# Key and query projection rebuilt on four column groups: high and low weight products kept apart in PSUM, remainders added on VectorE, duplicate rows copied on GpSimd, chunk order rearranged

A Trainium2 kernel in raw Bass, reviewed for correctness before it was run.

## The reference

~~~python
import numpy as np
import jax
import jax.numpy as jnp
def _softmax(x, axis=-1):
    return jax.nn.softmax(x, axis=axis)
def _gelu(x):
    return jax.nn.gelu(x, approximate=True)
def _silu(x):
    return jax.nn.silu(x)
def _sigmoid(x):
    return jax.nn.sigmoid(x)
def _layernorm(x, axis=-1, eps=1e-5):
    m = jnp.mean(x, axis=axis, keepdims=True)
    v = jnp.var(x, axis=axis, keepdims=True)
    return (x - m) / jnp.sqrt(v + eps)
def _scatter_add(tgt, idx, src, axis=0):
    return tgt.at[idx].add(src)
def _segment_sum(src, seg, n):
    return jax.ops.segment_sum(src, seg, n)
kernel_name = 'mk_conv_seq_d1_conv_nchw256_136b67'
def setup_inputs(seed: int = 0):
    np.random.seed(seed)
    _w = jnp.asarray
    def _rec_inputs():
        import jax
        import jax.numpy as jnp
        _gk = jax.random.key(seed)
        x = -0.0002928 + 1 * jax.random.normal(jax.random.fold_in(_gk, 1), (4, 256, 64, 64), jnp.float32)
        return x
    x = _rec_inputs()
    def _L0_conv_setup():
        import jax, jax.numpy as jnp
        import numpy as np
        B, C, H, W = (4, 256, 64, 64)
        CK = C // 8
        key = jax.random.key(seed)
        ks = jax.random.split(key, 9)
        s = 0.02
        return {'x': jax.random.normal(ks[0], (B, C, H, W), dtype=jnp.float32), 'Wq': jax.random.normal(ks[1], (CK, C), dtype=jnp.float32) * s, 'bq': jnp.zeros((CK,), dtype=jnp.float32), 'Wk': jax.random.normal(ks[2], (CK, C), dtype=jnp.float32) * s, 'bk': jnp.zeros((CK,), dtype=jnp.float32), 'Wv': jax.random.normal(ks[3], (C, C), dtype=jnp.float32) * s, 'bv': jnp.zeros((C,), dtype=jnp.float32), 'gamma': jnp.asarray(0.01, dtype=jnp.float32), 'Wf': jax.random.normal(ks[4], (C, 2 * C), dtype=jnp.float32) * s, 'bf': jnp.zeros((C,), dtype=jnp.float32)}
    _L0_conv_all = _L0_conv_setup()
    _L0_conv_in = {k: v for k, v in _L0_conv_all.items() if k in ('Wq', 'bq', 'Wk', 'bk', 'Wv', 'bv', 'gamma', 'Wf', 'bf', )}
    del _L0_conv_all
    return {
        "x": x,
        "L0_conv_Wq": _L0_conv_in["Wq"],
        "L0_conv_bq": _L0_conv_in["bq"],
        "L0_conv_Wk": _L0_conv_in["Wk"],
        "L0_conv_bk": _L0_conv_in["bk"],
        "L0_conv_Wv": _L0_conv_in["Wv"],
        "L0_conv_bv": _L0_conv_in["bv"],
        "L0_conv_gamma": _L0_conv_in["gamma"],
        "L0_conv_Wf": _L0_conv_in["Wf"],
        "L0_conv_bf": _L0_conv_in["bf"],
    }
def reference(x, L0_conv_Wq, L0_conv_bq, L0_conv_Wk, L0_conv_bk, L0_conv_Wv, L0_conv_bv, L0_conv_gamma, L0_conv_Wf, L0_conv_bf):
    import jax
    import jax.numpy as jnp
    def _L0_conv_ref(x, Wq, bq, Wk, bk, Wv, bv, gamma, Wf, bf):
        import jax, jax.numpy as jnp
        import numpy as np
        B, C, H, W = (4, 256, 64, 64)
        CK = C // 8
        b, c, h, w = x.shape
        n = h * w
        xf = x.reshape(b, c, n)
        q = jnp.einsum('oc,bcn->bon', Wq, xf) + bq[None, :, None]
        k = jnp.einsum('oc,bcn->bon', Wk, xf) + bk[None, :, None]
        v = jnp.einsum('oc,bcn->bon', Wv, xf) + bv[None, :, None]
        d_k = q.shape[1]
        att = jnp.einsum('bdi,bdj->bij', q, k) / jnp.sqrt(jnp.asarray(d_k, x.dtype))
        att = jax.nn.softmax(att, axis=-1)
        out = jnp.einsum('bcj,bij->bci', v, att).reshape(b, c, h, w)
        out = gamma * out
        cat = jnp.concatenate([out, x], axis=1)
        fused = jnp.einsum('oc,bchw->bohw', Wf, cat) + bf[None, :, None, None]
        return fused
    def _gn(v, G=32, eps=1e-5):
        B_, C_, H_, W_ = v.shape
        g = v.reshape(B_, G, C_ // G, H_, W_)
        m = jnp.mean(g, axis=(2, 3, 4), keepdims=True)
        s = jnp.var(g, axis=(2, 3, 4), keepdims=True)
        return ((g - m) / jnp.sqrt(s + eps)).reshape(v.shape)
    def _ln_c(v, eps=1e-6):
        m = jnp.mean(v, axis=1, keepdims=True)
        s = jnp.var(v, axis=1, keepdims=True)
        return (v - m) / jnp.sqrt(s + eps)
    def _ln_t(v, eps=1e-5):
        m = jnp.mean(v, axis=-1, keepdims=True)
        s = jnp.var(v, axis=-1, keepdims=True)
        return (v - m) / jnp.sqrt(s + eps)
    def _to_tokens(v):
        B_, C_, H_, W_ = v.shape
        return v.reshape(B_, C_, H_ * W_).transpose(0, 2, 1)
    def _from_tokens(t, like):
        B_, C_, H_, W_ = like.shape
        return t.transpose(0, 2, 1).reshape(B_, C_, H_, W_)
    x = _L0_conv_ref(x, L0_conv_Wq, L0_conv_bq, L0_conv_Wk, L0_conv_bk, L0_conv_Wv, L0_conv_bv, L0_conv_gamma, L0_conv_Wf, L0_conv_bf)
    return x
_drawn_inputs = setup_inputs
def setup_inputs(seed=0):
    import zlib
    import numpy as np
    out = dict(_drawn_inputs(seed))
    spreads = {'L0_conv_bq': (0.0, 2.0),
     'L0_conv_bk': (0.0, 2.0),
     'L0_conv_bv': (0.0, 2.0),
     'L0_conv_bf': (0.0, 0.1)}
    factors = {'L0_conv_Wq': 25.934, 'L0_conv_Wk': 25.584, 'L0_conv_Wv': 25.517}
    for name, (base, spread) in spreads.items():
        noise = np.random.default_rng([zlib.crc32(name.encode()), seed]).standard_normal(out[name].shape)
        drawn = base * np.exp(spread * noise) if base else spread * noise
        out[name] = jnp.asarray(drawn.astype(out[name].dtype))
    for name, factor in factors.items():
        out[name] = (out[name] * factor).astype(out[name].dtype)
    return out
~~~

## The kernel before

This version passed the check below.

Parts that the change does not touch are left out, as marked.

~~~python
import concourse.bass as bass
from concourse import mybir
from contextlib import ExitStack
F32 = mybir.dt.float32
F32R = mybir.dt.float32r
ALU = mybir.AluOpType
ACT = mybir.ActivationFunctionType
AX_X = mybir.AxisListType.X
P = 128
W = 512
def attention_conv(nc, x, wkqT, wv, wf1T, wf2T, vectors, out):
    IMAGES, C_IN, N = x.shape
    CK = wkqT.shape[1] // 2
    VECTORS = vectors.shape[1]
    KT = C_IN // P
    CHUNKS = N // W
    JT = N // P
    JC = W // P
    I = 256
    BLOCKS = N // I
    IT = I // P
    JQ = 4
    QUADS = JT // JQ
    STEPS = BLOCKS * QUADS
    SLOTS = 12
    AHEAD = 12
    HALVES = 2 * STEPS
    BANKS = 4
    CV = C_IN + 2
    OUTS = 3
    R3 = 3 * CK
    SQ = 32
    GROUPS = P // SQ
    CT = C_IN // SQ
    LANDED = 16 * GROUPS
    SCALE = float(CK) ** -0.5
    assert C_IN == KT * P == 2 * P and R3 == 96 and CHUNKS == 8 and BLOCKS == 16 and QUADS == 8 and OUTS == 3
    BETWEEN = {2: 8, 3: 9, 4: 10, 5: 11}
    MADE = {q: k for k, q in enumerate((0, 1, 8, 2, 9, 3, 10, 4, 11, 5, 6, 7))}
    USES = [len(range(r, BLOCKS, OUTS)) for r in range(OUTS)]
    x_v = x.rearrange("b (k p) n -> b p k n", p=P)
    out_v = out.rearrange("b (c q) n -> b q c n", q=SQ)
    conv_d = nc.dram_tensor("conv_d", (IMAGES, C_IN, N), F32, kind="Internal").ap()
    conv_v = conv_d.rearrange("b (k p) n -> b p k n", p=P)
    conv_q = conv_d.rearrange("b (c q) n -> b q c n", q=SQ)
    with ExitStack() as ctx:
        def sb(name, shape, dt):
            return ctx.enter_context(nc.sbuf_tensor(name, shape, dt))
        def sem(name):
            return ctx.enter_context(nc.semaphore(name))
# ... lines 51 to 67 left out
        top_over = sb("top_over", [P // 2, I // 32], F32)
        top_half = sb("top_half", [P // 2, I // 32], F32)
        top_all = sb("top_all", [P, I // 32], F32)
        inv = sb("inv", [P, IT], F32)
        ident = sb("ident", [P, P], F32)
        wvf_hi = sb("wvf_hi", [P, KT, C_IN], F32R)
        wvf_lo = sb("wvf_lo", [P, KT, C_IN], F32R)
        wf2_hi = sb("wf2_hi", [P, KT, C_IN], F32R)
        wf2_lo = sb("wf2_lo", [P, KT, C_IN], F32R)
        wkq_hi = sb("wkq_hi", [P, KT, 4, CK], F32R)
        wkq_lo = sb("wkq_lo", [P, KT, 4, CK], F32R)
        bkkqq = sb("bkkqq", [P, 1], F32)
        vec = sb("vec", [P, VECTORS], F32)
        bias = sb("bias", [P, KT], F32)
        bv_c, bf_c, gam = vec[:, 0:KT], vec[:, KT:2 * KT], vec[:, 2 * KT:2 * KT + 1]
        bkq = vec[:, 2 * KT + 1:2 * KT + 2]
        wv_raw = raw[:, 8, 0:2]
        wf1_raw = raw[:, 8, 2:4]
        wf2_raw = raw[:, 9, 0:2]
        wkq_raw = raw[:, 9, 2, 0:KT * 2 * CK].rearrange("p (k n) -> p k n", k=KT)
        wkq_twice = raw[:, 9, 2, 0:KT * 2 * CK].rearrange("p (u c) -> p u c", c=CK).unsqueeze(2).broadcast_to(
            (P, KT * 2, 2, CK))
        ps_s = ctx.enter_context(nc.psum_tensor("ps_s", [P, BANKS, 2, I], F32))
        ps_p = ctx.enter_context(nc.psum_tensor("ps_p", [P, 2, W], F32))
        ps_o = ctx.enter_context(nc.psum_tensor("ps_o", [P, 2, W], F32))
        wkq_loaded, wvf_loaded, wf2_loaded = sem("wkq_loaded"), sem("wvf_loaded"), sem("wf2_loaded")
        vec_loaded = sem("vec_loaded")
        wkq_hi_done, wf2_hi_done, wvf_hi_done = sem("wkq_hi_done"), sem("wf2_hi_done"), sem("wvf_hi_done")
        wkq_split, wf2_split, wvf_split = sem("wkq_split"), sem("wf2_split"), sem("wvf_split")
        wvf_ready, id_zeroed, id_made, ones_done = sem("wvf_ready"), sem("id_zeroed"), sem("id_made"), sem("ones_done")
        x_loaded = [sem(f"x_loaded{i}") for i in range(2)]
        x_hi_done, x_split = sem("x_hi_done"), sem("x_split")
        kq_ready, bkq_spread = sem("kq_ready"), sem("bkq_spread")
        k_hi_done, q_hi_done, k_out, q_out = sem("k_hi_done"), sem("q_hi_done"), sem("k_out"), sem("q_out")
        conv_ready, conv_done = sem("conv_ready"), sem("conv_done")
        conv_stored = [sem(f"conv_stored{i}") for i in range(2)]
        v_ready, v_hi_done, v_free = sem("v_ready"), sem("v_hi_done"), sem("v_free")
        s_ready, raw_done, max_done = sem("s_ready"), sem("raw_done"), sem("max_done")
        top_j_done, top_t_done, top_group_done = sem("top_j_done"), sem("top_t_done"), sem("top_group_done")
        half_over, half_done, quarter_over = sem("half_over"), sem("half_done"), sem("quarter_over")
        quarter_done, half_filled, top_all_done = sem("quarter_done"), sem("half_filled"), sem("top_all_done")
        m_done, sub0_half, sub0_done, hi0_half = sem("m_done"), sem("sub0_half"), sem("sub0_done"), sem("hi0_half")
        sub_done, hi_done, p_done, lo_done, pv_done = (
            sem("sub_done"), sem("hi_done"), sem("p_done"), sem("lo_done"), sem("pv_done"))
        o_half_ready = sem("o_half_ready")
        inv_done, o_scaled, o_turned, finished = sem("inv_done"), sem("o_scaled"), sem("o_turned"), sem("finished")
        half_turned, half_finished = sem("half_turned"), sem("half_finished")
        conv_loaded = [sem(f"conv_loaded{i}") for i in range(OUTS)]
        stored = [sem(f"stored{i}") for i in range(OUTS)]
        def span(c):
            return slice(c * W, (c + 1) * W)
        def snap(eng, value):
            return value if isinstance(value, int) else eng.snap(value)
        def store_piece(queue, b, n, i, g):
# ... lines 122 to 144 left out
        def _(sp):
# ... lines 146 to 148 left out
            def store_conv(b, c):
                for ot in range(KT):
                    sp.wait_ge(conv_done, b * (2 * CHUNKS) + (2 * c + ot + 1))
                    sp.dma_start(conv_v[bass.ds(b, 1), :, ot, span(c)].rearrange("b p n -> p (b n)"),
                                 conv_st[:, ot]).then_inc(conv_stored[ot], 16)
# ... lines 154 to 161 left out
            def store(b, n):
                sp.wait_ge(finished, b * BLOCKS + (n + 1))
                for i in range(IT):
                    for g in range(GROUPS):
# ... lines 166 to 171 left out
            def project_image(b):
                for c in range(CHUNKS):
                    if c + 2 < CHUNKS:
                        sp.wait_ge(x_split, b * CHUNKS + (c + 1))
                        load_x(b, c + 2)
                    store_conv(b, c)
            def attend_image(b, last_image):
                if not last_image:
                    for c in range(2):
                        sp.wait_ge(x_split, b * CHUNKS + (CHUNKS - 1 + c))
                        load_x(b + 1, c)
                for i in range(2):
                    sp.wait_ge(conv_stored[i], b * (16 * CHUNKS) + 16 * CHUNKS)
                for n in range(OUTS):
                    load_conv(b, n)
# ... lines 187 to 209 left out
        def _(pe):
            def fold_weights():
# ... lines 212 to 217 left out
                for ot in range(KT):
                    for k in range(KT):
                        last = nc.tensor.matmul(ps_s[:, 0, ot, 0:1], wf1_raw[:, k, ot * P:(ot + 1) * P], bv_c[:, k:k + 1],
                                                start=(k == 0), stop=(k == KT - 1))
                last.then_inc(wvf_ready, 1)
            def warm_up():
                pe.wait_ge(id_made, 1)
                for _ in range(12):
                    nc.tensor.matmul(ps_s[:, 0, 0, 0:P], ident[:], ident[:], start=True, stop=True)
            def product3(dst, a_hi, a_lo, b_hi, b_lo, halfway=None, hi_first=False):
                terms = [(a, b, k) for k in range(KT) for a, b in ((a_hi, b_hi), (a_hi, b_lo), (a_lo, b_hi))]
                if hi_first:
# ... lines 230 to 235 left out
                return last
            def x_hi(c):
                return hi[:, c % 2].rearrange("p (k n) -> p k n", k=KT)
            def x_lo(c):
                return lo[:, c % 2].rearrange("p (k n) -> p k n", k=KT)
            def scores(base, made, jq, n):
                for half in range(2):
# ... lines 243 to 245 left out
                    for jl in range(2):
                        j = jq * JQ + 2 * half + jl
                        last = nc.tensor.matmul(ps_s[:, h % BANKS, jl], keys[:, j * P:(j + 1) * P],
                                                queries[:, bass.ds(n * I, I)], start=True, stop=True)
                    last.then_inc(s_ready, 1)
            def project(b, c, first):
                C = snap(pe, b * CHUNKS + c)
                start = first and c == 0
                finishing = not first and c == 0
                last_chunk = c == CHUNKS - 1
                def project_kq(c, C):
                    if c == 0:
                        pe.wait_ge(x_hi_done, C + 1)
                    else:
                        pe.wait_ge(x_split, C + 1)
                    product3(ps_p[:, 0], lambda k: wkq_hi[:, k], lambda k: wkq_lo[:, k],
                             lambda k: x_hi(c)[:, k, :], lambda k: x_lo(c)[:, k, :],
                             (lambda: pe.wait_ge(x_split, C + 1)) if c == 0 else None, c == 0).then_inc(kq_ready, 1)
                def convolve(dst, ot, halfway=None):
                    product3(dst, lambda k: wf2_hi[:, k, ot * P:(ot + 1) * P],
                             lambda k: wf2_lo[:, k, ot * P:(ot + 1) * P],
                             lambda k: x_hi(c)[:, k, :], lambda k: x_lo(c)[:, k, :], halfway).then_inc(conv_ready, 1)
                def project_values(j):
                    if j % 2 == 0:
                        pe.wait_ge(v_free, C * 2 + (j // 2 + 1))
                    last = product3(ps_o[:, j // 2, (j % 2) * C_IN:(j % 2 + 1) * C_IN],
                                    lambda k: x_hi(c)[:, k, j * P:(j + 1) * P], lambda k: x_lo(c)[:, k, j * P:(j + 1) * P],
                                    lambda k: wvf_hi[:, k], lambda k: wvf_lo[:, k])
                    if j % 2:
                        last.then_inc(v_ready, 1)
                def early_scores(q):
                    scores(b * HALVES, MADE[q], q % QUADS, q // QUADS)
                if last_chunk:
                    pe.wait_ge(k_out, C + 1)
                    early_scores(c)
                    for j in range(JC):
                        project_values(j)
                    pe.wait_ge(q_out, C + 1)
                    convolve(ps_p[:, 0], 0)
                    pe.wait_ge(conv_done, C * 2)
                    convolve(ps_p[:, 1], 1)
                    return
                if start:
                    warm_up()
                    pe.wait_ge(wkq_split, 1)
                elif finishing:
                    pe.wait_ge(lo_done, b * STEPS)
                else:
                    pe.wait_ge(k_out, C)
                project_kq(c, C)
                if start:
                    fold_weights()
                    pe.wait_ge(wf2_split, 1)
                    convolve(ps_p[:, 1], 0)
                    pe.wait_ge(wvf_split, 1)
                    pe.wait_ge(ones_done, 1)
                if finishing:
                    pe.wait_ge(o_scaled, b * (BLOCKS * IT) - 1)
                project_values(0)
                project_values(1)
                if not start:
                    pe.wait_ge(conv_done, C * 2)
                    convolve(ps_p[:, 1], 0)
                if finishing:
                    pe.wait_ge(o_scaled, b * (BLOCKS * IT))
                project_values(2)
                project_values(3)
                pe.wait_ge(k_out, C + 1)
                pe.wait_ge(q_out, C + 1)
                if c in BETWEEN:
                    early_scores(BETWEEN[c])
                if c == CHUNKS - 2:
                    early_scores(c)
                    project_kq(c + 1, C + 1)
                pe.wait_ge(conv_done, C * 2 + 1)
                convolve(ps_p[:, 1], 1)
                if c < CHUNKS - 2:
                    early_scores(c)
            def attend(b, n, r, last_image):
                B = snap(pe, b * BLOCKS + n)
                Q = snap(pe, B * QUADS)
                H = snap(pe, Q * 2)
                first, last_block = isinstance(n, int) and n == 0, isinstance(n, int) and n == BLOCKS - 1
                def scores_ahead(t):
                    if isinstance(n, int) and n * QUADS + t + AHEAD >= STEPS:
                        return
                    a = t + AHEAD
                    for half in range(2):
                        pe.wait_ge(max_done, H + (2 * a + half - BANKS + 1))
                        for jl in range(2):
                            j = a % QUADS * JQ + 2 * half + jl
                            last = nc.tensor.matmul(ps_s[:, (2 * a + half) % BANKS, jl],
                                                    keys[:, j * P:(j + 1) * P],
                                                    queries[:, bass.ds((n + a // QUADS) * I, I)], start=True, stop=True)
                        last.then_inc(s_ready, 1)
                def values(t, i, v, p, width, opens, closes, tiles=range(JQ)):
                    for jl in tiles:
# ... lines 343 to 352 left out
                def trail(t, i):
                    last = values(t, i, val_hi, lo, CV, False, t == QUADS - 1)
                    if i == IT - 1:
                        last.then_inc(pv_done, 1)
                    elif t == QUADS - 1:
                        last.then_inc(o_half_ready, 1)
                def lead_first():
                    pe.wait_ge(hi0_half, b + 1)
                    for two in (range(0, 2), range(2, JQ)):
                        if two[0]:
                            pe.wait_ge(hi_done, Q + 1)
                        for i in range(IT):
                            if two[0] == 0:
                                pe.wait_ge(v_free, b * (2 * CHUNKS) + (2 * CHUNKS + 1 + i))
                            values(0, i, val_hi, hi, CV, True, False, two)
                            values(0, i, val_lo, hi, C_IN, False, False, two)
                for t in range(QUADS):
# ... lines 370 to 384 left out
                    elif t == QUADS - 1:
# ... lines 386 to 389 left out
                        trail(t, 1)
                    else:
                        lead(t, 1)
                        scores_ahead(t)
                        pe.wait_ge(lo_done, Q + (t + 1))
                        trail(t, 0)
                        trail(t, 1)
            images(pe, project, attend, lambda b: None)
        @block.scalar
        def _(act):
            act.dma_start(wkq_raw, wkqT.rearrange("(k p) n -> p k n", p=P)).then_inc(wkq_loaded, 16)
            act.wait_ge(id_made, 1)
            nc.scalar.activation(inv[:, 0:1], ident[:, 0:1], ACT.Exp)
            act.wait_ge(wkq_loaded, 16)
            nc.scalar.activation(wkq_hi[:].rearrange("p k (u r) c -> p (k u) r c", r=2), wkq_twice, ACT.Copy).then_inc(wkq_hi_done, 1)
            def split_x(b, c):
                act.wait_ge(x_loaded[c % 2], b * (8 * CHUNKS) + 16 * (c // 2 + 1))
                nc.scalar.activation(hi[:, c % 2], xf[:, c % 2].rearrange("p k n -> p (k n)"),
                                     ACT.Copy).then_inc(x_hi_done, 1)
            def keep_scores(base, made, slot):
                for half in range(2):
                    act.wait_ge(s_ready, base + (2 * made + half + 1))
                    nc.scalar.activation(raw[:, slot, 2 * half:2 * half + 2], ps_s[:, (2 * made + half) % BANKS],
                                         ACT.Copy).then_inc(raw_done, 1)
            def project(b, c, first):
                C = snap(act, b * CHUNKS + c)
                start = first and c == 0
                finishing = not first and c == 0
                last_chunk = c == CHUNKS - 1
                def kq_hi(c, C):
                    act.wait_ge(kq_ready, C + 1)
                    nc.scalar.activation(keys[0:2 * CK, span(c)], ps_p[0:2 * CK, 0], ACT.Identity,
                                         bias=bkkqq[0:2 * CK]).then_inc(k_hi_done, 1)
                    for to in (0, 2 * CK):
                        last = nc.scalar.activation(queries[to:to + CK, span(c)], ps_p[2 * CK:R3, 0], ACT.Identity,
                                                    bias=bkkqq[2 * CK:R3])
                    last.then_inc(q_hi_done, 1)
                def conv_out(src, ot, C=C):
                    act.wait_ge(conv_ready, C * 2 + (ot + 1))
                    if not start:
                        act.wait_ge(conv_stored[ot], C * 16)
                    nc.scalar.activation(conv_st[:, ot], src, ACT.Identity, bias=bias[:, ot:ot + 1]).then_inc(conv_done, 1)
                def values_out(h):
                    act.wait_ge(v_ready, C * 2 + (h + 1))
                    nc.scalar.activation(val_hi[:, c * JC + 2 * h:c * JC + 2 * h + 2, 0:C_IN],
                                         ps_o[:, h].rearrange("p (j c) -> p j c", j=2), ACT.Copy).then_inc(v_hi_done, 1)
                def early_scores(q):
                    keep_scores(b * HALVES, MADE[q], q)
                if last_chunk:
                    early_scores(c)
                    conv_out(ps_p[:, 1], 1, C - 1)
                    values_out(0)
                    values_out(1)
                    conv_out(ps_p[:, 0], 0)
                    conv_out(ps_p[:, 1], 1)
                    act.wait_ge(sub0_half, b + 1)
# ... lines 446 to 453 left out
                if start:
                    split_x(0, 0)
                    act.wait_ge(wf2_loaded, 16)
                    nc.scalar.activation(wf2_hi[:], wf2_raw, ACT.Copy).then_inc(wf2_hi_done, 1)
                    act.wait_ge(vec_loaded, 16)
                    act.wait_ge(bkq_spread, 1)
                kq_hi(c, C)
                if start:
                    act.wait_ge(wvf_ready, 1)
                    nc.scalar.activation(wvf_hi[:], ps_o[:, :, 0:C_IN], ACT.Copy, scale=gam).then_inc(wvf_hi_done, 1)
                    act.wait_ge(wvf_split, 1)
                if finishing:
                    act.wait_ge(pv_done, b * STEPS)
                elif not start:
                    act.wait_ge(conv_ready, C * 2)
                split_x(b, c + 1)
                values_out(0)
                conv_out(ps_p[:, 1], 0)
                values_out(1)
                if c in BETWEEN:
                    early_scores(BETWEEN[c])
                if c == CHUNKS - 2:
                    early_scores(c)
                    kq_hi(c + 1, C + 1)
                else:
                    conv_out(ps_p[:, 1], 1)
                    early_scores(c)
            def exponential_hi(t, slot):
                nc.scalar.activation(hi[:, t % 2], raw[:, slot].rearrange("p j i -> p (j i)"), ACT.Exp,
                                     scale=SCALE).then_inc(hi_done, 1)
            def exponential(Q, t, slot):
                if not (isinstance(Q, int) and Q + t == 0):
                    act.wait_ge(lo_done, Q + t)
                nc.scalar.activation(ps_p[:].rearrange("p h n -> p (h n)"), raw[:, slot].rearrange("p j i -> p (j i)"),
                                     ACT.Exp, scale=SCALE).then_inc(p_done, 1)
            def attend(b, n, r, last_image):
                B = snap(act, b * BLOCKS + n)
                Q = snap(act, B * QUADS)
                H = snap(act, Q * 2)
                first, last_block = isinstance(n, int) and n == 0, isinstance(n, int) and n == BLOCKS - 1
                for t in range(QUADS):
                    if t < QUADS - 1 or not last_block:
                        if first and t == 0:
                            act.wait_ge(conv_ready, b * (2 * CHUNKS) + 2 * CHUNKS)
                        else:
                            act.wait_ge(pv_done, Q + t)
# ... lines 500 to 506 left out
                        keep_scores(H, t + AHEAD, (QUADS * r + t) % SLOTS)
            def finish_last(b):
                act.wait_ge(half_finished, IT)
                for g in range(GROUPS // 2, GROUPS):
                    store_piece(act, b - 1, BLOCKS - 1, IT - 1, g)
            images(act, project, attend, finish_last)
        @block.vector
        def _(dve):
            nc.vector.memset(val_hi[:, :, C_IN:CV].bitcast(F32), 1.0).then_inc(ones_done, 1)
            dve.wait_ge(wkq_hi_done, 1)
            nc.vector.tensor_tensor(wkq_lo[:].rearrange("p k (u r) c -> p (k u) r c", r=2), wkq_twice,
                                    wkq_hi[:].bitcast(F32).rearrange("p k (u r) c -> p (k u) r c", r=2), ALU.subtract).then_inc(wkq_split, 1)
            def spread_bkq():
                dve.wait_ge(vec_loaded, 16)
                for g, u in enumerate((0, 0, 1, 1)):
                    last = nc.vector.tensor_copy(bkkqq[g * CK:(g + 1) * CK], bkq[u * CK:(u + 1) * CK])
                last.then_inc(bkq_spread, 1)
            def setup_wf2():
                dve.wait_ge(wf2_hi_done, 1)
                nc.vector.tensor_tensor(wf2_lo[:], wf2_raw, wf2_hi[:].bitcast(F32), ALU.subtract).then_inc(wf2_split, 1)
            def setup_values():
                dve.wait_ge(wvf_hi_done, 1)
                nc.vector.scalar_tensor_tensor(wvf_lo[:], ps_o[:, :, 0:C_IN], gam, wvf_hi[:].bitcast(F32),
                                               ALU.mult, ALU.subtract)
                nc.vector.scalar_tensor_tensor(bias[:], ps_s[:, 0, 0:KT, 0], gam, bf_c, ALU.mult, ALU.add).then_inc(wvf_split, 1)
            dve.sem_inc(v_free, 2)
            def split_x(C, c):
                dve.wait_ge(x_hi_done, C + 1)
                nc.vector.tensor_tensor(lo[:, c % 2], xf[:, c % 2].rearrange("p k n -> p (k n)"), hi[:, c % 2].bitcast(F32),
                                        ALU.subtract).then_inc(x_split, 1)
            def fold_scores(base, made, old, new, halves=(0, 1)):
                for half in halves:
# ... lines 539 to 541 left out
                    if half == 0 and old is None:
                        nc.vector.tensor_copy(top[:, new], scores).then_inc(max_done, 1)
                    else:
                        dve.wait_ge(max_done, base + h)
                        nc.vector.tensor_tensor(top[:, new], scores, top[:, new if half else old],
                                                ALU.max).then_inc(max_done, 1)
            def reduce_top(folded):
                dve.wait_ge(max_done, folded)
                nc.vector.tensor_tensor(top_j[:], top[:, 0, 0], top[:, 0, 1], ALU.max).then_inc(top_j_done, 1)
            def turn_top(B):
                dve.wait_ge(top_j_done, B + 1)
                nc.vector.transpose(top_turned[:], top_j[:]).then_inc(top_t_done, 1)
            def reduce_turned(B):
                dve.wait_ge(top_t_done, B + 1)
                nc.vector.tensor_reduce(top_group[:].unsqueeze(2), top_turned[:].rearrange("p (u k) -> p u k", k=32), AX_X,
                                        ALU.max).then_inc(top_group_done, 1)
            def top_across(B):
                dve.wait_ge(top_group_done, B + 1)
                nc.vector.tensor_copy(top_over[:], top_group[P // 2:P]).then_inc(half_over, 1)
                dve.wait_ge(half_over, B + 1)
                nc.vector.tensor_tensor(top_half[:], top_group[0:P // 2], top_over[:], ALU.max).then_inc(half_done, 1)
                dve.wait_ge(half_done, B + 1)
                nc.vector.tensor_copy(top_over[0:32], top_half[32:64]).then_inc(quarter_over, 1)
                dve.wait_ge(quarter_over, B + 1)
                nc.vector.tensor_tensor(top_all[0:32], top_half[0:32], top_over[0:32], ALU.max).then_inc(quarter_done, 1)
                dve.wait_ge(quarter_done, B + 1)
                nc.vector.tensor_copy(top_all[32:64], top_all[0:32]).then_inc(half_filled, 1)
                dve.wait_ge(half_filled, B + 1)
                nc.vector.tensor_copy(top_all[64:P], top_all[0:64]).then_inc(top_all_done, 1)
            def spread_top(B, r):
                dve.wait_ge(top_all_done, B + 1)
                nc.vector.transpose(top_m[:, r], top_all[:].unsqueeze(2).broadcast_to((P, I // 32, 32))).then_inc(m_done, 1)
            def subtract_first(B):
                dve.wait_ge(m_done, B + 1)
                for half, done in enumerate((sub0_half, sub0_done)):
                    two = raw[:, 0, 2 * half:2 * half + 2]
                    nc.vector.tensor_tensor(two, two, top_m[:, 0].unsqueeze(1).broadcast_to((P, 2, I)),
                                            ALU.subtract).then_inc(done, 1)
            def split_p(Q, t):
                dve.wait_ge(p_done, Q + (t + 1))
                nc.vector.tensor_tensor(lo[:, t % 2], ps_p[:].rearrange("p h n -> p (h n)"), hi[:, t % 2].bitcast(F32),
                                        ALU.subtract).then_inc(lo_done, 1)
            def normalise(B, i, first=False):
                if i == 0:
                    dve.wait_ge(o_half_ready, B + 1)
                else:
                    dve.wait_ge(pv_done, B * QUADS + QUADS)
                nc.vector.reciprocal(inv[:, i:i + 1], ps_o[:, i, C_IN:C_IN + 1]).then_inc(inv_done, 1)
                dve.wait_ge(inv_done, B * IT + (i + 1))
                if i == 0 and not first:
# ... lines 592 to 594 left out
            def turn_out(B):
                dve.wait_ge(o_scaled, (B + 1) * IT)
                nc.vector.transpose(o_turn[:], o_norm[:].rearrange("p i (c q) -> p c i q", q=SQ)).then_inc(o_turned, 1)
            def finish_image(b):
                normalise(b * BLOCKS - 1, 1)
                turn_out(b * BLOCKS - 1)
            def finish_tile(i):
                dve.wait_ge(o_scaled, IMAGES * BLOCKS * IT - IT + i + 1)
                nc.vector.transpose(o_turn[:, :, i], o_norm[:, i].rearrange("p (c q) -> p c q", q=SQ)).then_inc(half_turned, 1)
                dve.wait_ge(half_turned, i + 1)
                last = result[:, (BLOCKS - 1) % OUTS, :, i * SQ:(i + 1) * SQ]
                if i == 0:
                    dve.wait_ge(conv_loaded[0], IMAGES * (LANDED * IT * USES[0]))
                nc.vector.tensor_tensor(last, o_turn[:, :, i], last, ALU.add).then_inc(half_finished, 1)
            def finish_last(b):
                normalise(b * BLOCKS - 1, 1)
                finish_tile(1)
            def project(b, c, first):
                C = snap(dve, b * CHUNKS + c)
                start = first and c == 0
                finishing = not first and c == 0
                last_chunk = c == CHUNKS - 1
                def kq_lo(c, C):
                    dve.wait_ge(k_hi_done, C + 1)
                    nc.vector.scalar_tensor_tensor(keys[2 * CK:R3, span(c)], ps_p[0:CK, 0], bkkqq[0:CK],
                                                   keys[0:CK, span(c)].bitcast(F32), ALU.add,
                                                   ALU.subtract).then_inc(k_out, 1)
                    dve.wait_ge(q_hi_done, C + 1)
                    nc.vector.scalar_tensor_tensor(queries[CK:2 * CK, span(c)], ps_p[2 * CK:R3, 0], bkkqq[2 * CK:R3],
                                                   queries[2 * CK:R3, span(c)].bitcast(F32), ALU.add,
                                                   ALU.subtract).then_inc(q_out, 1)
                def values_lo(h):
                    dve.wait_ge(v_hi_done, C * 2 + (h + 1))
                    j2 = slice(c * JC + 2 * h, c * JC + 2 * h + 2)
                    nc.vector.tensor_tensor(val_lo[:, j2, :], ps_o[:, h].rearrange("p (j c) -> p j c", j=2),
                                            val_hi[:, j2, 0:C_IN].bitcast(F32), ALU.subtract).then_inc(v_free, 1)
                def early_scores(q):
                    fold_scores(b * HALVES, MADE[q], None if q % QUADS == 0 else q // QUADS, q // QUADS)
                if last_chunk:
                    early_scores(c)
                    reduce_top(b * HALVES + 2 * MADE[c] + 2)
                    turn_top(b * BLOCKS)
# ... lines 637 to 649 left out
                    finish_image(b)
                kq_lo(c, C)
                if start:
                    setup_values()
                split_x(C + 1, c + 1)
                values_lo(0)
                values_lo(1)
                if c in BETWEEN:
                    early_scores(BETWEEN[c])
                early_scores(c)
                if c == CHUNKS - 2:
                    kq_lo(c + 1, C + 1)
            def attend(b, n, r, last_image):
                B = snap(dve, b * BLOCKS + n)
                Q = snap(dve, B * QUADS)
                H = snap(dve, Q * 2)
                first, last_block = isinstance(n, int) and n == 0, isinstance(n, int) and n == BLOCKS - 1
                for t in range(QUADS):
                    if t == 0 and not first:
                        normalise(B - 1, 1)
                        if not (isinstance(n, int) and n * QUADS + AHEAD > STEPS):
                            fold_scores(H, AHEAD - 1, 0, 0, (1,))
# ... lines 672 to 676 left out
                    if t == QUADS - 1:
                        normalise(B, 0, first)
                        if last_block and last_image:
                            dve.wait_ge(finished, B)
                            finish_tile(0)
                    if t < QUADS - 1 or not last_block:
# ... lines 683 to 696 left out
            images(dve, project, attend, finish_last)
        @block.gpsimd
        def _(pool):
            nc.gpsimd.memset(ident[:], 0.0).then_inc(id_zeroed, 1)
            pool.wait_ge(id_zeroed, 1)
            nc.gpsimd.affine_select(out=ident[:], in_=ident[:], compare_op=ALU.not_equal, fill=1.0, base=0,
                                    pattern=[[-1, P]], channel_multiplier=1).then_inc(id_made, 1)
            def subtract_top(r, slot):
                nc.gpsimd.tensor_tensor(raw[:, slot], raw[:, slot], top_m[:, r].unsqueeze(1).broadcast_to((P, JQ, I)),
                                        ALU.subtract).then_inc(sub_done, 1)
            def add_conv(B, r, loaded):
                pool.wait_ge(o_turned, B + 1)
                pool.wait_ge(conv_loaded[r], loaded)
                nc.gpsimd.tensor_tensor(result[:, r], o_turn[:].rearrange("p c i q -> p c (i q)"), result[:, r],
                                        ALU.add).then_inc(finished, 1)
            def finish_image(b):
                add_conv(b * BLOCKS - 1, 0, b * (LANDED * IT * USES[0]))
            def project(b, c, first):
                if c == 0 and not first:
                    finish_image(b)
                if c == CHUNKS - 1:
                    pool.wait_ge(sub0_done, b + 1)
                    pool.sem_inc(sub_done, 1)
                    subtract_top(0, 1)
            def attend(b, n, r, last_image):
                B = snap(pool, b * BLOCKS + n)
                last_block = isinstance(n, int) and n == BLOCKS - 1
                for t in range(QUADS):
                    slot = (QUADS * r + t + 2) % SLOTS
                    if t == 4 and not (isinstance(n, int) and n == 0):
                        before = (r + OUTS - 1) % OUTS
                        use = (n - 1) // OUTS if isinstance(n, int) else (n - 1 - before) // OUTS
                        add_conv(B - 1, before, b * (LANDED * IT * USES[before]) + (use * (LANDED * IT) + LANDED * IT))
                    if t < QUADS - 2:
                        subtract_top(r, slot)
                    elif not last_block:
                        if t == QUADS - 2:
                            pool.wait_ge(m_done, B + 2)
                        subtract_top((r + 1) % OUTS, slot)
            images(pool, project, attend, lambda b: None)
def kernel(**inputs):
# ... lines 738 to 757 left out
    args = [nc.dram_tensor(name, a.shape, mybir.dt.from_np(a.dtype), kind="ExternalInput").ap()
            for name, a in arrays.items()]
    out = nc.dram_tensor("out", (images, c, h * w), F32, kind="ExternalOutput").ap()
# ... lines 761 to 764 left out
~~~

## The change

The projection used three split products per K-tile, with each key and query column group duplicated. The new version packs high and low weights side by side in one stationary operand, so two matmuls per K-tile give high and low parts in separate 32-partition groups. ScalarE writes the rounded high part once, VectorE adds the rounding remainder to the low-weight product, and GpSimd copies the duplicate high rows. PE waits move later, and the score matmuls wait for the rows they read.

~~~diff
--- before.py
+++ after.py
@@ -73,10 +73,11 @@
         wvf_hi = sb("wvf_hi", [P, KT, C_IN], F32R)
         wvf_lo = sb("wvf_lo", [P, KT, C_IN], F32R)
         wf2_hi = sb("wf2_hi", [P, KT, C_IN], F32R)
         wf2_lo = sb("wf2_lo", [P, KT, C_IN], F32R)
-        wkq_hi = sb("wkq_hi", [P, KT, 4, CK], F32R)
-        wkq_lo = sb("wkq_lo", [P, KT, 4, CK], F32R)
+        wkq_both = sb("wkq_both", [P, KT, 2, 2, CK], F32R)
+        wkq_high = sb("wkq_high", [P, KT, 2, 2, CK], F32R)
+        kq_rest = sb("kq_rest", [P, W], F32)
         bkkqq = sb("bkkqq", [P, 1], F32)
         vec = sb("vec", [P, VECTORS], F32)
         bias = sb("bias", [P, KT], F32)
         bv_c, bf_c, gam = vec[:, 0:KT], vec[:, KT:2 * KT], vec[:, 2 * KT:2 * KT + 1]
@@ -84,10 +85,9 @@
         wv_raw = raw[:, 8, 0:2]
         wf1_raw = raw[:, 8, 2:4]
         wf2_raw = raw[:, 9, 0:2]
         wkq_raw = raw[:, 9, 2, 0:KT * 2 * CK].rearrange("p (k n) -> p k n", k=KT)
-        wkq_twice = raw[:, 9, 2, 0:KT * 2 * CK].rearrange("p (u c) -> p u c", c=CK).unsqueeze(2).broadcast_to(
-            (P, KT * 2, 2, CK))
+        wkq_pair = raw[:, 9, 2, 0:KT * 2 * CK].rearrange("p (k u c) -> p k u c", k=KT, u=2)
         ps_s = ctx.enter_context(nc.psum_tensor("ps_s", [P, BANKS, 2, I], F32))
         ps_p = ctx.enter_context(nc.psum_tensor("ps_p", [P, 2, W], F32))
         ps_o = ctx.enter_context(nc.psum_tensor("ps_o", [P, 2, W], F32))
         wkq_loaded, wvf_loaded, wf2_loaded = sem("wkq_loaded"), sem("wvf_loaded"), sem("wf2_loaded")
@@ -97,8 +97,10 @@
         wvf_ready, id_zeroed, id_made, ones_done = sem("wvf_ready"), sem("id_zeroed"), sem("id_made"), sem("ones_done")
         x_loaded = [sem(f"x_loaded{i}") for i in range(2)]
         x_hi_done, x_split = sem("x_hi_done"), sem("x_split")
         kq_ready, bkq_spread = sem("kq_ready"), sem("bkq_spread")
+        k_rest_done, q_rest_done, k_copied, q_copied = sem("k_rest_done"), sem("q_rest_done"), sem("k_copied"), sem("q_copied")
+        kq_seen, wkq_zeroed = sem("kq_seen"), sem("wkq_zeroed")
         k_hi_done, q_hi_done, k_out, q_out = sem("k_hi_done"), sem("q_hi_done"), sem("k_out"), sem("q_out")
         conv_ready, conv_done = sem("conv_ready"), sem("conv_done")
         conv_stored = [sem(f"conv_stored{i}") for i in range(2)]
         v_ready, v_hi_done, v_free = sem("v_ready"), sem("v_hi_done"), sem("v_free")
@@ -253,15 +255,17 @@
                 start = first and c == 0
                 finishing = not first and c == 0
                 last_chunk = c == CHUNKS - 1
                 def project_kq(c, C):
-                    if c == 0:
-                        pe.wait_ge(x_hi_done, C + 1)
-                    else:
-                        pe.wait_ge(x_split, C + 1)
-                    product3(ps_p[:, 0], lambda k: wkq_hi[:, k], lambda k: wkq_lo[:, k],
-                             lambda k: x_hi(c)[:, k, :], lambda k: x_lo(c)[:, k, :],
-                             (lambda: pe.wait_ge(x_split, C + 1)) if c == 0 else None, c == 0).then_inc(kq_ready, 1)
+                    pe.wait_ge(x_hi_done, C + 1)
+                    for k in range(KT):
+                        nc.tensor.matmul(ps_p[:, 0], wkq_both[:, k].rearrange("p u r c -> p (u r c)"), x_hi(c)[:, k, :],
+                                         start=(k == 0), stop=False)
+                    pe.wait_ge(x_split, C + 1)
+                    for k in range(KT):
+                        last = nc.tensor.matmul(ps_p[:, 0], wkq_high[:, k].rearrange("p u r c -> p (u r c)"),
+                                                x_lo(c)[:, k, :], start=False, stop=(k == KT - 1))
+                    last.then_inc(kq_ready, 1)
                 def convolve(dst, ot, halfway=None):
                     product3(dst, lambda k: wf2_hi[:, k, ot * P:(ot + 1) * P],
                              lambda k: wf2_lo[:, k, ot * P:(ot + 1) * P],
                              lambda k: x_hi(c)[:, k, :], lambda k: x_lo(c)[:, k, :], halfway).then_inc(conv_ready, 1)
@@ -276,23 +280,26 @@
                 def early_scores(q):
                     scores(b * HALVES, MADE[q], q % QUADS, q // QUADS)
                 if last_chunk:
                     pe.wait_ge(k_out, C + 1)
+                    pe.wait_ge(k_copied, C + 1)
                     early_scores(c)
                     for j in range(JC):
                         project_values(j)
                     pe.wait_ge(q_out, C + 1)
+                    pe.wait_ge(q_copied, C + 1)
                     convolve(ps_p[:, 0], 0)
                     pe.wait_ge(conv_done, C * 2)
                     convolve(ps_p[:, 1], 1)
                     return
                 if start:
                     warm_up()
                     pe.wait_ge(wkq_split, 1)
+                    pe.wait_ge(wkq_hi_done, 2)
                 elif finishing:
                     pe.wait_ge(lo_done, b * STEPS)
                 else:
-                    pe.wait_ge(k_out, C)
+                    pe.wait_ge(q_out, C)
                 project_kq(c, C)
                 if start:
                     fold_weights()
                     pe.wait_ge(wf2_split, 1)
@@ -309,18 +316,23 @@
                 if finishing:
                     pe.wait_ge(o_scaled, b * (BLOCKS * IT))
                 project_values(2)
                 project_values(3)
-                pe.wait_ge(k_out, C + 1)
-                pe.wait_ge(q_out, C + 1)
                 if c in BETWEEN:
                     early_scores(BETWEEN[c])
                 if c == CHUNKS - 2:
+                    pe.wait_ge(q_out, C + 1)
+                    project_kq(c + 1, C + 1)
+                    pe.wait_ge(k_copied, C + 1)
                     early_scores(c)
-                    project_kq(c + 1, C + 1)
                 pe.wait_ge(conv_done, C * 2 + 1)
                 convolve(ps_p[:, 1], 1)
                 if c < CHUNKS - 2:
+                    pe.wait_ge(k_out, C + 1)
+                    pe.wait_ge(k_copied, C + 1)
+                    if c == 0:
+                        pe.wait_ge(q_out, C + 1)
+                        pe.wait_ge(q_copied, C + 1)
                     early_scores(c)
             def attend(b, n, r, last_image):
                 B = snap(pe, b * BLOCKS + n)
                 Q = snap(pe, B * QUADS)
@@ -400,9 +412,10 @@
             act.dma_start(wkq_raw, wkqT.rearrange("(k p) n -> p k n", p=P)).then_inc(wkq_loaded, 16)
             act.wait_ge(id_made, 1)
             nc.scalar.activation(inv[:, 0:1], ident[:, 0:1], ACT.Exp)
             act.wait_ge(wkq_loaded, 16)
-            nc.scalar.activation(wkq_hi[:].rearrange("p k (u r) c -> p (k u) r c", r=2), wkq_twice, ACT.Copy).then_inc(wkq_hi_done, 1)
+            nc.scalar.activation(wkq_high[:, :, :, 0], wkq_pair, ACT.Copy).then_inc(wkq_hi_done, 1)
+            nc.scalar.activation(wkq_both[:, :, :, 0], wkq_pair, ACT.Copy).then_inc(wkq_hi_done, 1)
             def split_x(b, c):
                 act.wait_ge(x_loaded[c % 2], b * (8 * CHUNKS) + 16 * (c // 2 + 1))
                 nc.scalar.activation(hi[:, c % 2], xf[:, c % 2].rearrange("p k n -> p (k n)"),
                                      ACT.Copy).then_inc(x_hi_done, 1)
@@ -417,14 +430,12 @@
                 finishing = not first and c == 0
                 last_chunk = c == CHUNKS - 1
                 def kq_hi(c, C):
                     act.wait_ge(kq_ready, C + 1)
-                    nc.scalar.activation(keys[0:2 * CK, span(c)], ps_p[0:2 * CK, 0], ACT.Identity,
-                                         bias=bkkqq[0:2 * CK]).then_inc(k_hi_done, 1)
-                    for to in (0, 2 * CK):
-                        last = nc.scalar.activation(queries[to:to + CK, span(c)], ps_p[2 * CK:R3, 0], ACT.Identity,
-                                                    bias=bkkqq[2 * CK:R3])
-                    last.then_inc(q_hi_done, 1)
+                    nc.scalar.activation(keys[0:CK, span(c)], ps_p[0:CK, 0], ACT.Identity,
+                                         bias=bkkqq[0:CK]).then_inc(k_hi_done, 1)
+                    nc.scalar.activation(queries[2 * CK:R3, span(c)], ps_p[2 * CK:R3, 0], ACT.Identity,
+                                         bias=bkkqq[2 * CK:R3]).then_inc(q_hi_done, 1)
                 def conv_out(src, ot, C=C):
                     act.wait_ge(conv_ready, C * 2 + (ot + 1))
                     if not start:
                         act.wait_ge(conv_stored[ot], C * 16)
@@ -472,10 +483,10 @@
                 values_out(1)
                 if c in BETWEEN:
                     early_scores(BETWEEN[c])
                 if c == CHUNKS - 2:
+                    kq_hi(c + 1, C + 1)
                     early_scores(c)
-                    kq_hi(c + 1, C + 1)
                 else:
                     conv_out(ps_p[:, 1], 1)
                     early_scores(c)
             def exponential_hi(t, slot):
@@ -512,11 +523,12 @@
             images(act, project, attend, finish_last)
         @block.vector
         def _(dve):
             nc.vector.memset(val_hi[:, :, C_IN:CV].bitcast(F32), 1.0).then_inc(ones_done, 1)
+            nc.vector.memset(wkq_high[:, :, :, 1].bitcast(F32), 0.0).then_inc(wkq_zeroed, 1)
             dve.wait_ge(wkq_hi_done, 1)
-            nc.vector.tensor_tensor(wkq_lo[:].rearrange("p k (u r) c -> p (k u) r c", r=2), wkq_twice,
-                                    wkq_hi[:].bitcast(F32).rearrange("p k (u r) c -> p (k u) r c", r=2), ALU.subtract).then_inc(wkq_split, 1)
+            nc.vector.tensor_tensor(wkq_both[:, :, :, 1], wkq_pair, wkq_high[:, :, :, 0].bitcast(F32),
+                                    ALU.subtract).then_inc(wkq_split, 1)
             def spread_bkq():
                 dve.wait_ge(vec_loaded, 16)
                 for g, u in enumerate((0, 0, 1, 1)):
                     last = nc.vector.tensor_copy(bkkqq[g * CK:(g + 1) * CK], bkq[u * CK:(u + 1) * CK])
@@ -615,15 +627,21 @@
                 finishing = not first and c == 0
                 last_chunk = c == CHUNKS - 1
                 def kq_lo(c, C):
                     dve.wait_ge(k_hi_done, C + 1)
-                    nc.vector.scalar_tensor_tensor(keys[2 * CK:R3, span(c)], ps_p[0:CK, 0], bkkqq[0:CK],
+                    nc.vector.scalar_tensor_tensor(kq_rest[CK:2 * CK], ps_p[0:CK, 0], bkkqq[0:CK],
                                                    keys[0:CK, span(c)].bitcast(F32), ALU.add,
-                                                   ALU.subtract).then_inc(k_out, 1)
+                                                   ALU.subtract).then_inc(k_rest_done, 1)
+                    dve.wait_ge(k_rest_done, C + 1)
+                    nc.vector.tensor_tensor(keys[2 * CK:R3, span(c)], ps_p[CK:2 * CK, 0], kq_rest[CK:2 * CK],
+                                            ALU.add).then_inc(k_out, 1)
                     dve.wait_ge(q_hi_done, C + 1)
-                    nc.vector.scalar_tensor_tensor(queries[CK:2 * CK, span(c)], ps_p[2 * CK:R3, 0], bkkqq[2 * CK:R3],
+                    nc.vector.scalar_tensor_tensor(kq_rest[R3:P], ps_p[2 * CK:R3, 0], bkkqq[2 * CK:R3],
                                                    queries[2 * CK:R3, span(c)].bitcast(F32), ALU.add,
-                                                   ALU.subtract).then_inc(q_out, 1)
+                                                   ALU.subtract).then_inc(q_rest_done, 1)
+                    dve.wait_ge(q_rest_done, C + 1)
+                    nc.vector.tensor_tensor(queries[CK:2 * CK, span(c)], ps_p[R3:P, 0], kq_rest[R3:P],
+                                            ALU.add).then_inc(q_out, 1)
                 def values_lo(h):
                     dve.wait_ge(v_hi_done, C * 2 + (h + 1))
                     j2 = slice(c * JC + 2 * h, c * JC + 2 * h + 2)
                     nc.vector.tensor_tensor(val_lo[:, j2, :], ps_o[:, h].rearrange("p (j c) -> p j c", j=2),
@@ -655,11 +673,11 @@
                 values_lo(0)
                 values_lo(1)
                 if c in BETWEEN:
                     early_scores(BETWEEN[c])
-                early_scores(c)
                 if c == CHUNKS - 2:
                     kq_lo(c + 1, C + 1)
+                early_scores(c)
             def attend(b, n, r, last_image):
                 B = snap(dve, b * BLOCKS + n)
                 Q = snap(dve, B * QUADS)
                 H = snap(dve, Q * 2)
@@ -710,12 +728,22 @@
                 nc.gpsimd.tensor_tensor(result[:, r], o_turn[:].rearrange("p c i q -> p c (i q)"), result[:, r],
                                         ALU.add).then_inc(finished, 1)
             def finish_image(b):
                 add_conv(b * BLOCKS - 1, 0, b * (LANDED * IT * USES[0]))
+                pool.wait_ge(finished, b * BLOCKS)
             def project(b, c, first):
                 if c == 0 and not first:
                     finish_image(b)
+                C = snap(pool, b * CHUNKS + c)
+                pool.wait_ge(k_hi_done, C + 1)
+                pool.sem_inc(kq_seen, 1)
+                nc.gpsimd.tensor_copy(keys[CK:2 * CK, span(c)], keys[0:CK, span(c)]).then_inc(k_copied, 1)
+                pool.wait_ge(q_hi_done, C + 1)
+                pool.wait_ge(k_copied, C + 1)
+                pool.sem_inc(kq_seen, 1)
+                nc.gpsimd.tensor_copy(queries[0:CK, span(c)], queries[2 * CK:R3, span(c)]).then_inc(q_copied, 1)
                 if c == CHUNKS - 1:
+                    pool.wait_ge(q_copied, C + 1)
                     pool.wait_ge(sub0_done, b + 1)
                     pool.sem_inc(sub_done, 1)
                     subtract_top(0, 1)
             def attend(b, n, r, last_image):
~~~

## The check

The check is the build for the chip, then a run in the instruction-level simulator with its race detector on. The run must end, and the outputs must be finite and agree with the reference within bounds. The ways it can end:

A. it passes
B. a data race: two accesses to the same memory (SBUF, PSUM or DRAM) that nothing orders, a PSUM bank conflict among them
C. a semaphore race: a wait that different increments can meet, or an increment or clear that is not ordered with a wait and can change what the wait sees
D. deadlock or hang: instructions wait on each other for ever, whether the build finds the cycle, the simulator stops, or the run times out
E. NaN or inf turns up in an output or on the way
F. wrong values: finite, but they differ from the reference by more than the check allows
G. a read of memory that was never written or still holds another tile's data, or an access out of bounds
H. the build refuses the kernel: no space, an operand or instruction that the hardware rules do not allow, or a check of the builder such as low-precision accumulation
I. the chip stops the program with an error

## The review, before the run

**Algebra and layout.** `wkq_both` holds [k_hi, k_lo, q_hi, q_lo] and `wkq_high` holds [k_hi, 0, q_hi, 0], each with 128 columns.
- `ps_p[0:32]` is w_hi·x_hi + w_hi·x_lo, and `ps_p[32:64]` is w_lo·x_hi. The query groups at 64 and 96 match.
- `kq_rest` is the first group plus bias minus its rounded value. Adding the second group gives the low part, so the terms equal the old three-term product.
- Keys remain hi, hi, lo, and queries remain hi, lo, hi.

**Setup.**
- ScalarE fills `wkq_high` first, so VectorE's `wait_ge(wkq_hi_done, 1)` covers what it reads. PE waits for 2, which covers `wkq_both`.
- Nobody waits on `wkq_zeroed`. The memset precedes the `wkq_split` instruction on VectorE's in-order queue. `bkq_spread` already relied on that rule, signalling only on the last of four copies.
- Both halves of both weight tensors are written. ScalarE and VectorE touch interleaved but disjoint columns. The bitcast memset follows the `val_hi` ones.

**PSUM bank `ps_p[:, 0]`.**
- ScalarE reads quadrant 0, then 2. VectorE reads 0 and 1 after `k_hi_done`, then 2 and 3 after `q_hi_done`. The two engines never share a quadrant at once.
- PE rewrites the bank only after `wait_ge(q_out, C)`. For chunk 7 it uses `wait_ge(q_out, C + 1)` inside chunk 6. `q_out` is the last VectorE read and follows both ScalarE reads.
- Chunk 0 of a later image still waits for `lo_done`. The last chunk's `convolve(ps_p[:, 0], 0)` waits for `q_out` and `q_copied`.

**Score operands.**
- Early scores use query columns 0 to 511 only, all from chunk 0. PE waits for `q_out` and `q_copied` at c == 0.
- `BETWEEN` at c = 2..5 uses key chunks 0..3, whose `k_out` and `k_copied` were awaited in earlier trips.
- Chunk 6 waits `q_out`, which implies `k_out`, plus `k_copied`. Chunk 7 waits both key semaphores.
- Before attention, `q_copied` ≥ C + 1 counts every query copy.

**Reuse.**
- The next write of `kq_rest` follows `k_hi_done`, then `kq_ready`, then PE's `q_out` wait, so it follows both reads. The two read-after-write pairs wait on `k_rest_done` and `q_rest_done`.
- Keys and queries of the next image are written after `kq_ready`, behind all earlier PE score reads. GpSimd's source reads are finished because PE awaited its copies.

**Counts.** `k_hi_done`, `q_hi_done`, both rest semaphores and both copied semaphores rise once per chunk. Waits use C + 1. `finished` equals b·16 after `finish_image(b)`. `kq_seen` is never awaited, so it can neither block nor race.

**Deadlock at chunk 6.**
- PE does `project_kq(7)`, then scores 6. ScalarE does `kq_hi(7)`, then scores 6. VectorE does `kq_lo(7)`, then scores 6. The orders agree.
- PE's inputs for `project_kq(7)` come from `kq_lo(6)` and `split_x(7)`, both issued earlier. Scores 6 use halves 20 and 21, which reuse banks last holding 16 and 17, folded in chunk 5.
- GpSimd's wait for the previous image's final block depends on VectorE's `finish_image` and conv loads issued during attention. Neither needs the new copies.

**Operand rules.**
- Start partitions are all 0, 32, 64 or 96. The `kq_rest` rows at 32 and 96 match the PSUM partitions they are added to.
- Each `scalar_tensor_tensor` has its SBUF input and pointer scalar in one quadrant, so the two-quadrant VectorE hazard in the Trainium skill's "VectorE: DVE Perf Modes" does not arise.
- GpSimd touches only SBUF. Its copies read rows ScalarE wrote, and waits separate consecutive Pool instructions.

**Space.** `kq_rest` adds 2 KiB per partition. Shapes inferred for the omitted allocations total about 209,000 bytes, against the roughly 208 KiB (212,992 bytes) usable per the skill page "SBUF — State Buffer". It fits by about 4 KB.

**Least trusted.** The GpSimd `tensor_copy` with float32r on both sides and a partition shift is new to this kernel. A builder objection there is the likeliest failure. The chunk 6 reordering comes next.

A 85%, B 4%, C 1%, D 3%, E 0.5%, F 2%, G 0.5%, H 3.5%, I 0.5%

Forecast: A.

## The result

The version passed the check.

## An earlier try

An earlier version of this change failed with a data race:

~~~text
RaceCondition: Serialization hazard (Pool instruction with Q7 core 0 reading SBUF partitions 64-79 then Pool instruction with Q7 core 4 reading SBUF partitions 64-79): the earlier instruction is Pool instruction #23 and engine Pool is only synchronized with Pool instructions through #22 when the current instruction issues; two Q7 cores both reading, or both writing, the same 16 SBUF partitions at the same time can corrupt data and hang the Pool engine (seen on trn2 hardware). Make the Pool engine wait for the earlier instruction's completion before it issues the current one.
Earlier instruction:
I-11001 :  PL TensorCopy out=[dt.float32r@queries_set+3584:[[4096, 32], [1, 512]]] in=[dt.float32r@queries_set+265728:[[4096, 32], [1, 512]]]  update:S[q_copied]++1
Current instruction:
I-11004 :  PL TensorTensor out=[dt.float32@raw_set+1024:[[12288, 128], [1, 1024]]] in=[dt.float32@raw_set+1024:[[12288, 128], [1, 1024]], dt.float32@top_m_set:[[768, 128], [0, 4], [1, 256]]] op=AluOpType.subtract  update:S[sub_done]++1
~~~

From that version to this one:

~~~diff
--- before.py
+++ after.py
@@ -723,29 +723,32 @@
                 nc.gpsimd.tensor_tensor(raw[:, slot], raw[:, slot], top_m[:, r].unsqueeze(1).broadcast_to((P, JQ, I)),
                                         ALU.subtract).then_inc(sub_done, 1)
             def add_conv(B, r, loaded):
                 pool.wait_ge(o_turned, B + 1)
                 pool.wait_ge(conv_loaded[r], loaded)
                 nc.gpsimd.tensor_tensor(result[:, r], o_turn[:].rearrange("p c i q -> p c (i q)"), result[:, r],
                                         ALU.add).then_inc(finished, 1)
             def finish_image(b):
                 add_conv(b * BLOCKS - 1, 0, b * (LANDED * IT * USES[0]))
+                pool.wait_ge(finished, b * BLOCKS)
             def project(b, c, first):
                 if c == 0 and not first:
                     finish_image(b)
                 C = snap(pool, b * CHUNKS + c)
                 pool.wait_ge(k_hi_done, C + 1)
                 pool.sem_inc(kq_seen, 1)
                 nc.gpsimd.tensor_copy(keys[CK:2 * CK, span(c)], keys[0:CK, span(c)]).then_inc(k_copied, 1)
                 pool.wait_ge(q_hi_done, C + 1)
+                pool.wait_ge(k_copied, C + 1)
                 pool.sem_inc(kq_seen, 1)
                 nc.gpsimd.tensor_copy(queries[0:CK, span(c)], queries[2 * CK:R3, span(c)]).then_inc(q_copied, 1)
                 if c == CHUNKS - 1:
+                    pool.wait_ge(q_copied, C + 1)
                     pool.wait_ge(sub0_done, b + 1)
                     pool.sem_inc(sub_done, 1)
                     subtract_top(0, 1)
             def attend(b, n, r, last_image):
                 B = snap(pool, b * BLOCKS + n)
                 last_block = isinstance(n, int) and n == BLOCKS - 1
                 for t in range(QUADS):
                     slot = (QUADS * r + t + 2) % SLOTS
                     if t == 4 and not (isinstance(n, int) and n == 0):
~~~

## Which parts matter

Each of these was run through the same check:

- the change without its part at lines 619 to 718 (from `nc.vector.scalar_tensor_tensor(keys[2 * CK:R3, span(c)], ps_p[0:CK, 0]`) of the kernel before: deadlocked ("DeadlockException: Deadlock detected! / simulate(): machine quiescent with 10 timeline(s) still parked — deadlock: /   core 0 I-10891: parked on SemWait { wait: SyncWait { sync_type: semaphore, id: 151, ant_name: Some("sub0_done"), wait_mode: sem_ge_imm, wait_value: Some(1), wait_reg: None }, receive_overhead_ns: 8 }")

## Why

**Pool queue.** This is the place the runs decide. The earlier try differed only by three missing Pool waits and failed with a data race.

The reported pair can be counted out. `queries_set+3584` is 7·512, so the first instruction is the chunk 7 query copy, reading from partition 64. `raw_set+1024` is slot 1, so the second is `subtract_top(0, 1)`. Core 0 read partitions 64-79 for the shifted copy, and core 4 read its own partitions 64-79 for the subtraction.

The subtraction waited for `sub0_done`, but that gave no order. `sub0_done` comes from the fold of all twelve score quads. PE issues the chunk 7 scores after `k_copied` and waits for `q_copied` only later, so the query copy is not in that chain. `pool.wait_ge(q_copied, C + 1)` now orders the pair.

The other two added waits were not run alone.
- `pool.wait_ge(finished, b * BLOCKS)` closes a similar pair: `add_conv` covers all 128 partitions, and the next key copy reads rows 0-31 for output rows 32-63. The count fits: 15 additions inside `attend` plus one in `finish_image` give 16 per image.
- `pool.wait_ge(k_copied, C + 1)` stands between two copies whose reads (0-31, then 64-95) do not meet each other, and neither do their writes (32-63, then 0-31). No run shows that it is needed.

**Copies and their readers.** The run without lines 619 to 718 dropped the new VectorE chain, VectorE's new chunk 6 order and the GpSimd copies with the new Pool waits, while PE kept its waits. In code order, PE at chunk 0 reaches `pe.wait_ge(k_copied, C + 1)` before `early_scores(c)`. No instruction left raises `k_copied`, so no scores are issued. ScalarE and VectorE then wait for scores, and Pool, with nothing earlier to stop it, stands at `pool.wait_ge(sub0_done, b + 1)`. The message prints one of ten parked timelines, on that name. This shows the parts belong together, not that every line in the group is needed.

**PSUM bank `ps_p[:, 0]`.** The PE waits on `k_out` and `q_out` in the middle of each trip gave way to later or per-chunk ones. The wait before the next projection became `pe.wait_ge(q_out, C)`. Keeping `k_out` there would let PE rewrite the bank while VectorE still read groups 2 and 3 (not run). ScalarE may read group 2 while VectorE reads groups 0 and 1, but those are different 32-partition quadrants.

**VectorE chain.** `kq_rest` is written and then read by the next instruction. `dve.wait_ge(k_rest_done, C + 1)` and its `q_rest_done` twin order that. Without them the add could read stale rows (not run).

**Score operands.** Early quads run from 0 to 11, so they use query blocks 0 and 1, which are columns 0-511 and all chunk 0. PE waits for `q_copied` at c == 0. `BETWEEN` at c = 2..5 reads key chunks 0..3, awaited in earlier trips. Chunks 6 and 7 wait for their own `k_copied`.

**Numbers.** `wkq_both` and `wkq_high` keep the same three product terms, and the second stationary is zero in groups 1 and 3. The memset of those columns precedes `wkq_split` on VectorE, and PE waits for `wkq_split`. Without the memset the product would read unwritten memory, which the simulator fills with NaN (not run).

**Not settled.** Nothing shows what the never-awaited `kq_seen` increments do, or whether the chunk 6 reordering matters for correctness.

## On a chip

The Pool hazard is one the tool message itself says was seen on trn2 hardware, and reads of different quadrants of one PSUM bank ran clean there according to the Trainium skill's "PSUM — Partial Sum Buffer". Whether a float32r GpSimd copy that shifts partitions gives the same bits on a chip rests on nothing shown.

## The review in hindsight

The forecast was right. The deciding step for the riskiest place was "waits separate consecutive Pool instructions", and the code bears it out for the copies and the full-width instructions around them, though not for every consecutive pair: each copy is followed by a wait on its own completion before a full-width Pool instruction can meet it.

That step was too thin. It offered "Its copies read rows ScalarE wrote", which speaks of data dependence, while the hazard that stopped the earlier try is two Pool cores reading the same 16 partitions with no data passing between them. The review did not list which core touches which partitions, nor show that `sub0_done` leaves the chunk 7 query copy unordered. Writing out rows 64-95 for the copy and 0-127 for `subtract_top` would have shown why `pool.wait_ge(q_copied, C + 1)` carries the weight.

It also trusted least "The GpSimd `tensor_copy` with float32r on both sides and a partition shift" as a builder objection. The instruction was the right one to doubt; the builder accepted it, and its partition shift mattered for ordering. The bank, operand and count checks agree with the printed code.

## What to carry to other kernels

When a GpSimd copy that shifts partitions is added beside other Pool instructions, list for each instruction which 16-partition groups are read and written and by which core. If two cores can read, or write, the same group, or one touches bytes that the other writes, make Pool wait for the earlier instruction's completion, even when the tensors are unrelated. A wait on another engine's result orders an earlier Pool instruction only if that result depends on its completion or on that of a later Pool compute instruction, so follow the chain back. When copies feed waits on another engine, keep the producer and the wait in the same change, since dropping the producer deadlocked this kernel.
